# A change to a kernel

A Trainium2 kernel in raw Bass. Each change is traced through the code before it is run; then its result is given, and at the end why.

## The inputs

From the reference program:

~~~python
kernel_name = 'mk_prb_d2_jaxref_r4_4f7185'
~~~

The reference program's inputs, by name, type and shape:

~~~text
L0_attn_x: float32 [16, 512, 256]
L0_attn_Wq: float32 [1024, 256]
L0_attn_Wk: float32 [1024, 256]
L0_attn_Wv: float32 [1024, 256]
L0_attn_Wa: float32 [1024, 256]
L0_attn_ba: float32 [1024]
L0_attn_Wb: float32 [16, 256]
L0_attn_bb: float32 [16]
L0_attn_Wg: float32 [1024, 256]
L0_attn_Wo: float32 [256, 1024]
L0_attn_qcw: float32 [1024, 1, 4]
L0_attn_qcb: float32 [1024]
L0_attn_kcw: float32 [1024, 1, 4]
L0_attn_kcb: float32 [1024]
L0_attn_vcw: float32 [1024, 1, 4]
L0_attn_vcb: float32 [1024]
L0_attn_ln_w: float32 [64]
L0_attn_ln_b: float32 [64]
L0_ffn_W_base: float32 [256, 256]
L0_ffn_b_base: float32 [256]
L0_ffn_gate_W: float32 [10, 256]
L0_ffn_gate_b: float32 [10]
L0_ffn_lora_down: float32 [10, 4, 256]
L0_ffn_lora_up: float32 [10, 256, 4]
L1_attn_w_qkv: float32 [256, 768]
L1_attn_b_qkv: float32 [768]
L1_attn_w_out: float32 [256, 256]
L1_attn_b_out: float32 [256]
L1_ffn_kernel: float32 [256, 256]
L1_ffn_bias: float32 [256]
L1_ffn_a: float32 [256, 16]
L1_ffn_b: float32 [16, 256]
~~~

## The kernel

This version passes the check below. Parts that the changes do not touch are left out, as marked.

~~~python
import numpy as np
import concourse.bass as bass
from concourse import mybir
from contextlib import ExitStack
B, T, HID = 16, 512, 256
H, DK, DV, TAPS = 16, 64, 64, 4
HD = H * DV
C = 16
GB = 8
GROUPS = B // GB
P = GB * C
STEPS = (T // C) * GROUPS
HP = H // 2
MT = 3 * HD // 128
ROW = DV + C
SLOT = DV + 2 * C
E, R = 10, 4
ER = E * R
EPS = 1e-5
F_BANKS = 2
F_START, F_USES, F2_USES = 14, 12, 4
def front1_use(s):
    return 4 * s if isinstance(s, int) and s < 2 else F_START + F_USES * (s - 2)
def cross_use(s):
# ... lines 25 to 36 stand in the diff
Y_BANKS = 3
STATE_AFTER_TAPS = (9, 12, 14, 16)
HALF, TAIL = C // 2, 3
HALF_START, HALF_END = (3, 4), (1, 2)
def token_ops(k):
    w = HALF - 1 - k
    return 1 + (0 if w == 0 else 1 + (w if w <= TAIL else 2))
TOKENS_OPS = sum(token_ops(k) for k in range(HALF))
FIRST_HALF_OPS = HALF_START[0] + TOKENS_OPS + HALF_END[0]
SOLVE_OPS = FIRST_HALF_OPS + HALF_START[1] + TOKENS_OPS + HALF_END[1]
def solved(r):
    return (FIRST_HALF_OPS if r >= HALF else 0) + HALF_START[r // HALF] + sum(map(token_ops, range(r % HALF))) + 1
DECAY_OPS, EB_OPS, ROWS_OPS = HALF + 1, HALF + 2, HALF + 4
def accumulated(r):
    return ROWS_OPS + (1 if r >= HALF else 0) + 3 * (r + 1)
POOL_OPS = accumulated(C - 1)
RSQRT_STEPS = 3
NORM_OPS = 6 + 2 * RSQRT_STEPS
H1, D1 = 16, 16
NT = T // 128
PARTS = 3
PAIRS = [(q, k) for q in range(PARTS) for k in range(PARTS - q)]
ROWS = D1 * len(PAIRS)
QK_TILES = 2 * H1 // 8
RSQRT_MAGIC = float(0x5F3759DF)
ROUND = 1.5 * 2.0 ** 23
f32 = mybir.dt.float32
bf16 = mybir.dt.bfloat16
i32 = mybir.dt.int32
u32 = mybir.dt.uint32
ALU = mybir.AluOpType
ACT = mybir.ActivationFunctionType
AX = mybir.AxisListType
def due(value):
    return not isinstance(value, int) or value > 0
def state_part(u):
    return 2 * (u // 4) + u % 2, u // 2 % 2
def held(engine, passed):
    engine.sem_inc(passed, 1)
def rsqrt_ops(nc, y, v, t, link):
    link(nc.vector.tensor_scalar(t.bitcast(i32), v.bitcast(i32), 1, None, ALU.logical_shift_right))
    link(nc.vector.tensor_scalar(y.bitcast(i32), t.bitcast(i32), -1.0, RSQRT_MAGIC, ALU.mult, ALU.add))
    for _ in range(3):
        link(nc.vector.tensor_tensor(t, y, y, ALU.mult))
        link(nc.vector.tensor_tensor(t, t, v, ALU.mult))
        link(nc.vector.tensor_scalar(t, t, -0.5, 1.5, ALU.mult, ALU.add))
        link(nc.vector.tensor_tensor(y, y, t, ALU.mult))
def dma_of(sems, n, g, ahead, each=16):
    return sems[(g + ahead) % GROUPS], each * (n + (g + ahead) // GROUPS + 1)
def slot_loop(nc, engine, slot, first, last, loop):
    for s in range(first, loop[0]):
        slot(s, (s - s % 2) // 2, s % 2, s, s)
    with nc.Fori(0, (loop[1] - loop[0] + 1) // 2, engines=[engine.engine], hint_back_edge=True) as i:
        for g in range(2):
            slot(2 * i + (loop[0] + g), i + loop[0] // 2, g, loop[0], loop[1])
    for s in range(loop[1] + 1, last + 1):
        slot(s, (s - s % 2) // 2, s % 2, s, s)
def layer0_recurrence(nc, ins, o_dram):
    def dram(name, shape):
        return nc.dram_tensor(name, shape, f32).ap()
    prod_dram = [dram(f"prod_dram{g}", [GB * 4, P, ROW]) for g in range(GROUPS)]
    v_dram = [dram(f"v_dram{g}", [C, GB, H, DV]) for g in range(GROUPS)]
    a_dram = [dram(f"a_dram{g}", [C, GB, H, DV]) for g in range(GROUPS)]
    beta_dram = [dram(f"beta_dram{g}", [GB, H, C]) for g in range(GROUPS)]
    upd_dram = [dram(f"upd_dram{g}", [GB, H, C, DV]) for g in range(GROUPS)]
    e_dram = [dram(f"e_dram{g}", [GB, H, HALF, DV]) for g in range(GROUPS)]
    x_dram = [dram(f"x_dram{g}", [C, GB, H, DV]) for g in range(GROUPS)]
    decay_dram = [dram(f"decay_dram{g}", [2, GB * HP, DV]) for g in range(GROUPS)]
    x = ins["L0_attn_x"]
    with ExitStack() as ctx:
        def sb(name, shape, dt=f32):
            return ctx.enter_context(nc.sbuf_tensor(name, shape, dt))
        def ps(name, shape):
# ... lines 110 to 145 left out
        xk = sb("xk", [128, C, DV])
        sc = sb("sc", [128, 2, HP, 2 * C])
# ... lines 148 to 167 left out
        f_filled, f_freed = sem("f_filled"), sem("f_freed")
# ... lines 169 to 175 left out
        e_wr, xe_in, x_wr, xk_in = ([sem(f"{name}{g}") for g in range(GROUPS)] for name in ("e_wr", "xe_in", "x_wr", "xk_in"))
        a_wr, beta_wr, v_wr, p_wr, qp_in, kp_in, vb_in, ab_in, nb_in, upd_wr, xd_in, dec_wr, db_in, o_wr = (
            [sem(f"{name}{g}") for g in range(GROUPS)] for name in
            ("a_wr", "beta_wr", "v_wr", "p_wr", "qp_in", "kp_in", "vb_in", "ab_in", "nb_in", "upd_wr", "xd_in",
             "dec_wr", "db_in", "o_wr"))
        solve_chain, pool_chain = sem("solve_chain"), sem("pool_chain")
        decayed = sem("decayed")
        sp_passed, pool_passed, pe_passed, dve_passed = map(sem, ("sp_passed", "pool_passed", "pe_passed", "dve_passed"))
        FIRST, LOOP, LAST = -4, (4, STEPS - 5), STEPS
        block = ctx.enter_context(nc.Block())
        def valid(lo, hi):
            return 0 <= lo and hi < STEPS
        def updates(lo, hi):
            return 0 <= lo and hi < STEPS - GROUPS
        @block.sync
        def _(sp):
            for tile, src in (
                (wqkv[:], ins["wqkv"].rearrange("(k p) n -> p k n", p=128)),
                (wa[:], ins["wa"].rearrange("(k p) n -> p k n", p=128)),
                (wbeta[:], ins["wbeta"].rearrange("(k p) n -> p k n", p=128)),
                (ba[:], ins["L0_attn_ba"].rearrange("(a n) -> a n", a=1)),
                (bb[:], ins["L0_attn_bb"].rearrange("(n a) -> n a", a=1)),
                (conv_w[:], ins["conv_w"]),
                (conv_b[:], ins["conv_b"]),
            ):
                sp.dma_start(tile, src).then_inc(consts_in, 16)
            def load_x(n, g):
                src = x[GB * g:GB * g + GB].rearrange("b (n t) c -> n b t c", t=C)
                sp.dma_start(xt[:], src[bass.ds(n, 1)]).then_inc(x_in[g], 16)
            def slot(s, n, g, lo, hi):
                o = 1 - g
                if updates(lo - 1, hi - 1):
                    t = s - 1
                    sp.wait_ge(*dma_of(upd_wr, n, g, -1))
                    held(sp, sp_passed)
                    if due(8 * t):
                        sp.wait_ge(d_filled, 8 * t)
                        held(sp, sp_passed)
                    for b in range(GB):
                        sp.dma_start(xd[C * b:C * b + C, :, b % 2, :],
                                     upd_dram[o][b].rearrange("h t i -> t h i")).then_inc(xd_in[o], 16)
                if valid(lo - 1, hi - 1):
                    sp.wait_ge(pool_chain, POOL_OPS * s)
                    held(sp, sp_passed)
                    dst = o_dram.rearrange("(n t) b h i -> n t b h i", t=C)[:, :, GB * o:GB * o + GB]
                    sp.dma_start(dst[bass.ds(n - 1 + g, 1)].rearrange("o t b h i -> (o b h) t i"), qp[:, o, :, 0:DV]).then_inc(o_wr[o], 16)
                if valid(lo + 1, hi + 1):
                    if due(SOLVE_OPS * s):
                        sp.wait_ge(solve_chain, SOLVE_OPS * s)
                        held(sp, sp_passed)
                    sp.wait_ge(*dma_of(a_wr, n, g, 1))
                    held(sp, sp_passed)
                    sp.dma_start(ab[:, o], a_dram[o].rearrange("t b h i -> (b h) t i")).then_inc(ab_in[o], 16)
                    sp.wait_ge(*dma_of(beta_wr, n, g, 1))
                    held(sp, sp_passed)
                    sp.dma_start(nb[:, o], beta_dram[o].rearrange("b h t -> (b h) t")).then_inc(nb_in[o], 16)
                if updates(lo, hi):
                    sp.wait_ge(pool_chain, POOL_OPS * s + DECAY_OPS)
                    held(sp, sp_passed)
                    if due(dma_of(db_in, n, g, -2, 32)[1]):
                        sp.wait_ge(*dma_of(db_in, n, g, -2, 32))
                        held(sp, sp_passed)
                    sp.dma_start(decay_dram[g].rearrange("two m i -> m two i"), acb[:]).then_inc(dec_wr[g], 16)
                if valid(lo, hi):
                    sp.wait_ge(solve_chain, SOLVE_OPS * s + FIRST_HALF_OPS)
                    held(sp, sp_passed)
                    if due(dma_of(xe_in, n, g, -2, 16 * GB)[1]):
                        sp.wait_ge(*dma_of(xe_in, n, g, -2, 16 * GB))
                        held(sp, sp_passed)
                    sp.dma_start(e_dram[g].rearrange("b h t i -> (b h) t i"), eb[:, 0:HALF]).then_inc(e_wr[g], 16)
                    sp.wait_ge(*dma_of(v_wr, n, g, 0))
                    held(sp, sp_passed)
                    sp.wait_ge(*dma_of(e_wr, n, g, 0))
                    held(sp, sp_passed)
# ... lines 250 to 255 stand in the diff
                    if due(s):
                        sp.wait_ge(decayed, s)
                        held(sp, sp_passed)
# ... lines 259 to 268 stand in the diff
                    held(sp, sp_passed)
                    load_x(n + 2, g)
                if valid(lo + 1, hi + 1):
                    src = prod_dram[o].rearrange("m (h k r) c -> (m h) k r c", h=4, k=2)
                    sp.wait_ge(*dma_of(p_wr, n, g, 1))
                    held(sp, sp_passed)
                    if due(SOLVE_OPS * s):
                        sp.wait_ge(solve_chain, SOLVE_OPS * s + solved(HALF))
                        held(sp, sp_passed)
                    elif valid(lo, hi):
                        sp.wait_ge(solve_chain, solved(HALF))
                        held(sp, sp_passed)
                    sp.dma_start(kp[:], src[:, 0]).then_inc(kp_in[o], 16)
                if updates(lo, hi):
                    sp.wait_ge(solve_chain, SOLVE_OPS * (s + 1))
                    held(sp, sp_passed)
                    if due(dma_of(xd_in, n, g, -2, 16 * GB)[1]):
                        sp.wait_ge(*dma_of(xd_in, n, g, -2, 16 * GB))
                        held(sp, sp_passed)
                    sp.dma_start(upd_dram[g].rearrange("b h t i -> (b h) (t i)"), eb[:]).then_inc(upd_wr[g], 16)
                if valid(lo + 1, hi + 1):
                    sp.wait_ge(*dma_of(v_wr, n, g, 1))
                    held(sp, sp_passed)
                    sp.dma_start(vb[:, o], v_dram[o].rearrange("t b h i -> (b h) t i")).then_inc(vb_in[o], 16)
                    if due(dma_of(o_wr, n, g, -1)[1]):
                        sp.wait_ge(*dma_of(o_wr, n, g, -1))
                        held(sp, sp_passed)
                    sp.dma_start(qp[:, o], src[:, 1]).then_inc(qp_in[o], 16)
                if lo == LAST:
                    for g in range(GROUPS):
                        sp.wait_ge(o_wr[g], 16 * STEPS // GROUPS)
            slot_loop(nc, sp, slot, FIRST, LAST, LOOP)
        @block.gpsimd
        def _(pool):
            nc.gpsimd.memset(ident[:], 0.0).then_inc(ident_done, 1)
            pool.wait_ge(ident_done, 1)
            nc.gpsimd.affine_select(out=ident[:], in_=ident[:], compare_op=ALU.not_equal, fill=1.0, base=0,
                                    pattern=[[-1, 128]], channel_multiplier=1).then_inc(ident_done, 1)
            pool.wait_ge(init_done, 1)
            def scale_values(s, n, g):
                pool.wait_ge(*dma_of(nb_in, n, g, 0))
                pool.wait_ge(*dma_of(vb_in, n, g, 0))
                held(pool, pool_passed)
                nc.gpsimd.tensor_tensor(vb[:, g], vb[:, g], nb[:, g].unsqueeze(2).to_broadcast([128, C, DV]),
                                        ALU.mult).then_inc(values_scaled, 1)
            def slot(s, n, g, lo, hi):
                if valid(lo, hi):
                    outputs(s, n, g, lo, hi)
                if valid(lo + 1, hi + 1):
                    scale_values(s + 1, n + g, 1 - g)
            def outputs(s, n, g, lo, hi):
                base, made = POOL_OPS * s, [0]
                def link(ins, back=0):
                    made[0] += 1
                    ins.then_inc(pool_chain, 1)
                    pool.wait_ge(pool_chain, base + made[0] - back)
                pool.wait_ge(*dma_of(ab_in, n, g, 0))
                if updates(lo - 1, hi - 1):
                    pool.wait_ge(*dma_of(upd_wr, n, g, -1))
                if due(SOLVE_OPS * s):
                    pool.wait_ge(solve_chain, SOLVE_OPS * s)
                held(pool, pool_passed)
                ebs = eb[:].rearrange("p (h t) i -> p h t i", h=2)
                abs_ = ab[:, g].rearrange("p (h t) i -> p h t i", h=2)
                link(nc.gpsimd.tensor_copy(ebs[:, :, HALF - 2], abs_[:, :, HALF - 1]))
                for r in range(HALF - 3, -1, -1):
                    link(nc.gpsimd.tensor_tensor(ebs[:, :, r], ebs[:, :, r + 1], abs_[:, :, r + 1], ALU.mult))
                link(nc.gpsimd.tensor_tensor(acs[:], ebs[:, :, 0], abs_[:, :, 0], ALU.mult))
                if updates(lo - 1, hi - 1):
                    pool.wait_ge(*dma_of(dec_wr, n, g, -1))
                link(nc.gpsimd.tensor_tensor(acb[:], acs[:, 0], acs[:, 1], ALU.mult))
                held(pool, pool_passed)
                link(nc.gpsimd.memset(ebs[:, :, HALF - 1], 1.0))
# ... lines 342 to 348 left out
                for r in range(C):
                    if r == HALF:
                        pool.wait_ge(*dma_of(xk_in, n, g, 0))
                        rest = qp[:, g, HALF:C, 0:DV]
                        held(pool, pool_passed)
                        link(nc.gpsimd.tensor_tensor(rest, rest, xk[:, HALF:C], ALU.add))
# ... lines 355 to 365 left out
        def _(pe):
# ... lines 367 to 369 left out
            def use(first, k):
                if due(first + k - F_BANKS + 1):
                    pe.wait_ge(f_freed, first + k - F_BANKS + 1)
                return f_bank[k % F_BANKS]
            def update(s, n, g, pairs):
                if pairs[0] == 0:
                    pe.wait_ge(f_freed, front2_use(s) + 2)
                    pe.wait_ge(*dma_of(xd_in, n, g, 0, 16 * GB))
                for p in pairs:
                    if due(8 * s + 2 * p):
                        pe.wait_ge(d_freed, 8 * s + 2 * p)
                    held(pe, pe_passed)
                    last = [None, None]
                    for k in range(4):
                        for par in range(2):
                            for e in range(2):
                                q, hh = state_part(2 * p + e)
                                h = 2 * (4 * hh + k) + par
                                last[e] = nc.tensor.matmul(d_bank[e][64 * par:64 * par + 64, 128 * k:128 * k + 128],
                                                           kt[32 * q:32 * q + 32, g, DK * h:DK * h + DK],
                                                           xd[32 * q:32 * q + 32, h, :, :], start=True, stop=True)
                    for mm in last:
                        mm.then_inc(d_filled, 1)
            def front2(s, n, g):
                for j in range(4):
                    bank = use(front2_use(s), j)
                    pe.wait_ge(silu_done, CONV_BANKS * s + j + 3)
                    for i in range(4):
                        mm = nc.tensor.transpose(bank[:, 128 * i:128 * i + 128], z[:, 4 * j + i, :], ident[:])
                    mm.then_inc(f_filled, 1)
            def products(s, n, g):
                if due(8 * (s - 1)):
                    pe.wait_ge(d_freed, 8 * (s - 1))
                pe.wait_ge(silu_done, CONV_BANKS * s + 5)
                for b in range(GB):
                    if due(8 * s + b - 1):
                        pe.wait_ge(p_freed, 8 * s + b - 1)
                    held(pe, pe_passed)
                    for hq in range(4):
                        for hpo in range(2):
                            for par in range(2):
                                at_ = 32 * (2 * hpo + par)
                                slot_ = st[g][64 * par:64 * par + 64, b, 2 * hq + hpo, :]
                                mm = nc.tensor.matmul(p_bank[b % 2][at_:at_ + 32, ROW * hq:ROW * hq + ROW],
                                                      slot_[:, DV:DV + 2 * C], slot_[:, 0:ROW], start=True, stop=True)
                    mm.then_inc(p_filled, 1)
            def transposed(s, g):
                bank = use(front1_use(s), 0)
                pe.wait_ge(xn_ready, s + 1)
                for k in range(2):
                    mm = nc.tensor.transpose(bank[:, 128 * k:128 * k + 128], xn[:, 128 * k:128 * k + 128], ident[:])
                mm.then_inc(f_filled, 1)
                pe.wait_ge(f_freed, front1_use(s) + 1)
            def gate(s, g, j):
                bank = use(front1_use(s), 1 + j)
                for k in range(2):
                    nc.tensor.matmul(bank[:], xnT[:, g, k, :], wa[:, k, 512 * j:512 * j + 512], start=k == 0, stop=False)
                nc.tensor.matmul(bank[:], ones[:], ba[:, 512 * j:512 * j + 512], start=False, stop=True).then_inc(f_filled, 1)
            def betas(s, g):
                bank = use(front1_use(s), 3)
                for k in range(2):
                    mm = nc.tensor.matmul(bank[0:H, 0:P], wbeta[:, k, :], xnT[:, g, k, :], start=k == 0, stop=k == 1)
                mm.then_inc(f_filled, 1)
            def scores(s, g):
                pe.wait_ge(keys_placed, s + 1)
                banks = [use(scores_use(s), par) for par in range(2)]
                held(pe, pe_passed)
                for hp in range(HP):
                    for par in range(2):
                        for q in range(4):
                            later = st[g][64 * par:64 * par + 64, 2 * q:2 * q + 2, hp, DV:DV + 2 * C]
                            mm = nc.tensor.matmul(banks[par][32 * q:32 * q + 32, 2 * C * hp:2 * C * hp + 2 * C],
                                                  z[64 * par:64 * par + 64, hp, 2 * C * q:2 * C * q + 2 * C],
                                                  later.rearrange("p b (k u t) -> p u b k t", k=2, u=2)[:, 1],
                                                  start=True, stop=True)
                        if hp == HP - 1:
                            mm.then_inc(f_filled, 1)
            def cross(s, n, g):
                pe.wait_ge(*dma_of(xe_in, n, g, 0, 16 * GB))
                for u in range(2):
                    bank = use(cross_use(s), u)
                    held(pe, pe_passed)
                    for k in range(HP):
                        h = HP * u + k
                        for q in range(4):
                            mm = nc.tensor.matmul(bank[32 * q:32 * q + 32, DV * k:DV * k + DV],
                                                  sc[32 * q:32 * q + 32, h % 2, h // 2, :],
                                                  xe[32 * q:32 * q + 32, DV * h:DV * h + DV], start=True, stop=True)
                    mm.then_inc(f_filled, 1)
            def project(s, g, j):
                if j < 2:
                    if due(8 * s):
                        pe.wait_ge(p_freed, 8 * s)
                elif j == 2:
                    if due(CONV_BANKS * s):
                        pe.wait_ge(silu_done, CONV_BANKS * s)
                else:
                    pe.wait_ge(silu_done, CONV_BANKS * s + j - 2)
                held(pe, pe_passed)
                bank = conv_bank(j)
                for i in range(4):
                    m = 4 * j + i
                    for k in range(2):
                        mm = nc.tensor.matmul(bank[:, 128 * i:128 * i + 128], wqkv[:, k, 128 * m:128 * m + 128],
                                              xnT[:, g, k, :], start=k == 0, stop=k == 1)
                mm.then_inc(c_filled, 1)
            def slot(s, n, g, lo, hi):
                front, ahead, state = valid(lo + 1, hi + 1), valid(lo + 2, hi + 2), updates(lo - 1, hi - 1)
                before = s - 1, n - 1 + g, 1 - g
                if front:
                    project(s + 1, 1 - g, 2)
                if ahead:
                    transposed(s + 2, g)
                    gate(s + 2, g, 0)
                if front:
                    project(s + 1, 1 - g, 3)
                if ahead:
                    gate(s + 2, g, 1)
                if front:
                    project(s + 1, 1 - g, 4)
                if state:
                    update(*before, (0,))
                if front:
                    project(s + 1, 1 - g, 5)
                if ahead:
                    betas(s + 2, g)
                if state:
                    update(*before, (1,))
                if valid(lo, hi):
                    cross(s, n, g)
                if state:
# ... lines 501 to 511 stand in the diff
            act.wait_ge(consts_in, 16 * 7)
            act.wait_ge(init_done, 1)
            def filled(first, k):
                act.wait_ge(f_filled, first + k + 1)
                return f_bank[k % F_BANKS]
            def evict(s, g, j):
                act.wait_ge(c_filled, CONV_BANKS * s + j + 1)
                bank = conv_bank(j)
                now = bank.rearrange("p (m b t) -> p m b t", m=4, b=GB)
                rows = y[:, j % Y_BANKS]
                nc.scalar.activation(rows[:, :, :, 0:TAPS - 1], halo[:, g, 4 * j:4 * j + 4], ACT.Copy).then_inc(halo_done, 1)
                act.wait_ge(halo_done, CONV_BANKS * s + j + 1)
                nc.scalar.activation(halo[:, g, 4 * j:4 * j + 4], now[:, :, :, C - TAPS + 1:], ACT.Copy)
                nc.scalar.activation(rows[:, :, :, TAPS - 1:], now, ACT.Copy).then_inc(y_copied, 1)
                act.wait_ge(y_copied, CONV_BANKS * s + j + 1)
                for i in range(4):
                    m = 4 * j + i
                    last = nc.scalar.activation(bank[:, 128 * i:128 * i + 128], bank[:, 128 * i:128 * i + 128], ACT.Identity,
                                                bias=conv_b[:, m:m + 1], scale=conv_w[:, m, TAPS - 1:TAPS])
                last.then_inc(z_started, 1)
            def silu(s, g, j):
                act.wait_ge(conv_chain, CONV_OPS * s + CONV_OPS // CONV_BANKS * (j + 1))
# ... lines 534 to 540 stand in the diff
                                         bank.rearrange("p (h b t) -> p b h t", h=4, b=GB), ACT.Silu).then_inc(silu_done, 1)
                else:
                    nc.scalar.activation(z[:, 4 * j - 8:4 * j - 4, :], bank.rearrange("p (h t) -> p h t", h=4),
                                         ACT.Silu).then_inc(silu_done, 1)
            def place_keys(s, g):
                act.wait_ge(silu_done, CONV_BANKS * s + 4)
                if due(8 * (s - 1)):
                    act.wait_ge(p_filled, 8 * (s - 1))
                nc.scalar.activation(st[g][:, :, :, DV:DV + C], z[:, 0:HP, :].rearrange("p h (b t) -> p b h t", b=GB),
                                     ACT.Copy, scale=float(DK) ** -0.5).then_inc(keys_placed, 1)
            def front2(s, n, g):
                if due(8 * (s - 1)):
                    act.wait_ge(d_filled, 8 * (s - 1))
                if due(dma_of(v_wr, n, g, -1)[1]):
                    act.wait_ge(*dma_of(v_wr, n, g, -1))
                for j in range(4):
                    bank = filled(front2_use(s), j)
                    dst = kt[:, g] if j < 2 else vt
                    nc.scalar.activation(dst[:, 512 * (j % 2):512 * (j % 2) + 512], bank[:], ACT.Copy,
                                         scale=float(DK) ** -0.5 if j < 2 else 1.0).then_inc(f_freed, 1)
                act.wait_ge(f_freed, front2_use(s) + F2_USES)
                if due(dma_of(vb_in, n, g, -2)[1]):
                    act.wait_ge(*dma_of(vb_in, n, g, -2))
                act.dma_start(v_dram[g].rearrange("t b h i -> b t (h i)"), vt[:]).then_inc(v_wr[g], 16)
            def masked_scores(s, g):
                for par in range(2):
                    bank = filled(scores_use(s), par)
                    at_ = bank[:, 0:2 * C * HP].rearrange("p (h c) -> p h c", h=HP)
                    for b in range(2):
                        last = nc.scalar.activation(sc[:, par, :, C * b:C * b + C], at_[:, :, C * b:C * b + C], ACT.Copy,
                                                    scale=batch_mask[:, b:b + 1])
                    last.then_inc(f_freed, 1)
            def crossed(s, n, g):
                act.wait_ge(*dma_of(p_wr, n, g, 0))
                if due(dma_of(x_wr, n, g, -1)[1]):
                    act.wait_ge(*dma_of(x_wr, n, g, -1))
                for u in range(2):
                    bank = filled(cross_use(s), u)
                    nc.scalar.activation(xo[:, 512 * u:512 * u + 512], bank[:], ACT.Copy).then_inc(f_freed, 1)
                act.wait_ge(f_freed, cross_use(s) + 2)
                if due(dma_of(xk_in, n, g, -2)[1]):
                    act.wait_ge(*dma_of(xk_in, n, g, -2))
                act.dma_start(x_dram[g].rearrange("t b h i -> b t (h i)"), xo).then_inc(x_wr[g], 16)
            def products(s, n, g):
                if due(dma_of(x_wr, n, g, -1)[1]):
                    act.wait_ge(*dma_of(p_wr, n, g, -1))
                    act.wait_ge(*dma_of(x_wr, n, g, -1))
                for b in range(GB):
                    act.wait_ge(p_filled, 8 * s + b + 1)
                    nc.scalar.activation(prod[:, b, :], p_bank[b % 2][:, 0:4 * ROW], ACT.Copy).then_inc(p_freed, 1)
                act.wait_ge(p_freed, 8 * s + 8)
                if due(dma_of(qp_in, n, g, -2)[1]):
                    act.wait_ge(*dma_of(qp_in, n, g, -2))
                if due(dma_of(kp_in, n, g, -2)[1]):
                    act.wait_ge(*dma_of(kp_in, n, g, -2))
                act.dma_start(prod_dram[g].rearrange("m p c -> p m c"), prod[:].rearrange("p b (q c) -> p (b q) c", c=ROW)).then_inc(p_wr[g], 16)
            def transposed(s, g):
                bank = filled(front1_use(s), 0)
                nc.scalar.activation(xnT[:, g].rearrange("p k t -> p (k t)"), bank[:, 0:2 * P], ACT.Copy).then_inc(f_freed, 1)
            def gates(s, n, g):
                if due(dma_of(a_wr, n, g, -1)[1]):
                    act.wait_ge(*dma_of(a_wr, n, g, -1))
                for j in range(2):
                    bank = filled(front1_use(s), 1 + j)
                    nc.scalar.activation(at[:, 512 * j:512 * j + 512], bank[:], ACT.Sigmoid).then_inc(f_freed, 1)
                act.wait_ge(f_freed, front1_use(s) + 3)
                if due(dma_of(ab_in, n, g, -2)[1]):
                    act.wait_ge(*dma_of(ab_in, n, g, -2))
                act.dma_start(a_dram[g].rearrange("t b h i -> b t (h i)"), at[:]).then_inc(a_wr[g], 16)
            def betas(s, n, g):
                bank = filled(front1_use(s), 3)
                if due(dma_of(beta_wr, n, g, -1)[1]):
                    act.wait_ge(*dma_of(beta_wr, n, g, -1))
                nc.scalar.activation(bt[:], bank[0:H, 0:P], ACT.Sigmoid, bias=bb[:]).then_inc(f_freed, 1)
                act.wait_ge(f_freed, front1_use(s) + 4)
                nc.scalar.activation(bt[:], bt[:], ACT.Copy, scale=-1.0).then_inc(bneg_done, 1)
                act.wait_ge(bneg_done, s + 1)
                if due(dma_of(nb_in, n, g, -2)[1]):
                    act.wait_ge(*dma_of(nb_in, n, g, -2))
                act.dma_start(beta_dram[g].rearrange("b h t -> h b t"), bt[:].rearrange("h (b t) -> h b t", b=GB)).then_inc(beta_wr[g], 16)
            def slot(s, n, g, lo, hi):
                front, ahead, state = valid(lo + 1, hi + 1), valid(lo + 2, hi + 2), updates(lo - 1, hi - 1)
                if front:
                    evict(s + 1, 1 - g, 2)
# ... lines 625 to 636 stand in the diff
                if valid(lo, hi):
# ... lines 638 to 650 stand in the diff
            for g in range(2):
                nc.vector.memset(st[g][:, :, :, 0:DV], 0.0)
            nc.vector.memset(xd[:], 0.0)
            nc.vector.memset(vt[:], 0.0)
            dve.wait_ge(ident_done, 2)
            own = ident[:].rearrange("p (q b u r) -> p b u q r", q=4, b=2, u=2)
            nc.vector.tensor_reduce(batch_mask[:], own[:, :, 0], AX.XY, ALU.add).then_inc(norm_chain, 1)
            dve.wait_ge(norm_chain, 1)
            nc.vector.tensor_scalar(batch_mask[:], batch_mask[:], float(DK) ** -0.5, None, ALU.mult)
            nc.vector.memset(ones[:], 1.0)
            nc.vector.memset(halo[:], 0.0).then_inc(init_done, 1)
            dve.wait_ge(consts_in, 16 * 7)
            dve.wait_ge(init_done, 1)
            def conv(s, k):
                j, tap = k // (TAPS - 1), k % (TAPS - 1)
                if tap == 0:
                    dve.wait_ge(z_started, CONV_BANKS * s + j + 1)
                for i in range(4):
                    m = 4 * j + i
                    if tap:
                        dve.wait_ge(conv_chain, CONV_OPS * s + 4 * k + i - 3)
                    zz = conv_bank(j)[:, 128 * i:128 * i + 128].rearrange("p (b t) -> p b t", b=GB)
                    nc.vector.scalar_tensor_tensor(
                        out=zz, in0=y[:, j % Y_BANKS, i, :, tap:tap + C], scalar=conv_w[:, m, tap:tap + 1], in1=zz,
                        op0=ALU.mult, op1=ALU.add).then_inc(conv_chain, 1)
            def decay(s, n, g):
                dve.wait_ge(*dma_of(db_in, n, g, 0, 32))
                dve.wait_ge(p_filled, 8 * (s + 1))
                sv = st[g][:, :, :, 0:DV]
                nc.vector.tensor_tensor(sv.rearrange("p b h i -> p (b h) i"), sv.rearrange("p b h i -> p (b h) i"), db[:],
                                        ALU.mult).then_inc(decayed, 1)
            def state(s, g, u):
                q, hh = state_part(u)
                if u == 0:
                    dve.wait_ge(decayed, s + 1)
                dve.wait_ge(d_filled, 8 * s + u + 1)
                part = st[g][:, 2 * q:2 * q + 2, 4 * hh:4 * hh + 4, 0:DV]
                nc.vector.tensor_tensor(part, d_bank[u % 2][:].rearrange("p (h b i) -> p b h i", h=4, b=2), part,
                                        ALU.add).then_inc(d_freed, 1)
            def norm(s, n, g, meanwhile):
                base, made = NORM_OPS * s + 1, [0]
                def link(ins):
                    made[0] += 1
                    ins.then_inc(norm_chain, 1)
                    meanwhile()
                    dve.wait_ge(norm_chain, base + made[0])
                dve.wait_ge(x_in[g], 16 * (n + 1))
                link(nc.vector.bn_stats(bst[:], xt[:]))
                held(dve, dve_passed)
                link(nc.vector.bn_aggr(mv[:], bst[:]))
                link(nc.vector.tensor_scalar(var[:], mv[:, 1:2], EPS, None, ALU.add))
                link(nc.vector.tensor_scalar(mhalf[:], mv[:, 1:2], EPS, -0.5, ALU.add, ALU.mult))
                link(nc.vector.tensor_scalar(rstmp[:].bitcast(i32), var[:].bitcast(i32), 1, None, ALU.logical_shift_right))
                link(nc.vector.tensor_scalar(rs[:].bitcast(i32), rstmp[:].bitcast(i32), -1.0, RSQRT_MAGIC, ALU.mult, ALU.add))
                for _ in range(RSQRT_STEPS):
                    link(nc.vector.tensor_scalar(rstmp[:], rs[:], rs[:], mhalf[:], ALU.mult, ALU.mult))
                    link(nc.vector.tensor_scalar(rs[:], rstmp[:], 1.5, rs[:], ALU.add, ALU.mult))
                if due(s):
                    dve.wait_ge(f_filled, front1_use(s - 1) + 1)
                nc.vector.tensor_scalar(xn[:], xt[:], mv[:, 0:1], rs[:], ALU.subtract, ALU.mult).then_inc(xn_ready, 1)
            def half(s, n, g, later):
                base, made = SOLVE_OPS * s + FIRST_HALF_OPS * later, [0]
                t0 = HALF * later
                def link(ins, back=0):
                    made[0] += 1
                    ins.then_inc(solve_chain, 1)
                    dve.wait_ge(solve_chain, base + made[0] - back)
                if later:
                    dve.wait_ge(*dma_of(xk_in, n, g, 0))
                    dve.wait_ge(pool_chain, POOL_OPS * s + ROWS_OPS)
                    link(nc.vector.tensor_tensor(kp[:, t0, 0:DV], kp[:, t0, 0:DV], xk[:, 0], ALU.add), 1)
                    link(nc.vector.tensor_tensor(rows_bank[:, 1:HALF], kp[:, t0 + 1:C, 0:DV], xk[:, 1:HALF], ALU.add), 1)
                else:
# ... lines 724 to 762 left out
            def slot(s, n, g, lo, hi):
                update, front, now = updates(lo - 1, hi - 1), valid(lo + 1, hi + 1), valid(lo, hi)
                if front:
# ... lines 766 to 772 left out
                def between_halves():
                    k = next(groups, None)
                    if k is not None and front:
# ... lines 776 to 779 left out
                if valid(lo + 3, hi + 3):
# ... lines 781 to 829 left out
        self.before = [0] * WORK_BANKS if not attention else [first[k] + full[k] * b for k in range(WORK_BANKS)]
# ... lines 831 to 840 left out
def layer0_end_and_layer1(nc, ins, o_dram, out):
    x = ins["L0_attn_x"]
    part_dram = [nc.dram_tensor(f"part_dram{m}", [PARTS, D1, 8, T], bf16).ap() for m in range(QK_TILES)]
    with ExitStack() as ctx:
# ... lines 845 to 948 left out
        sp_passed, pe_passed, dve_passed = map(sem, ("sp_passed2", "pe_passed2", "dve_passed2"))
# ... lines 950 to 959 left out
        def _(sp):
# ... lines 961 to 981 left out
            def write_parts(m, done):
                sp.wait_ge(parts_ready, done + m + 1)
                held(sp, sp_passed)
                for c in range(PARTS):
                    sp.dma_start(part_dram[m][c].rearrange("d h t -> h d t"), parts[:, m, c, :]).then_inc(part_wr[m], 16)
            def read_stack(m, b):
                sp.wait_ge(part_wr[m], 16 * PARTS * (b + 2))
                held(sp, sp_passed)
# ... lines 990 to 999 left out
            def body(b, turn, attention, tiles_, more):
                def load(bt, j):
                    if due(NT * bt + j - 1):
                        sp.wait_ge(xn2_chain, x1_stats(bt, j - 2))
                    held(sp, sp_passed)
# ... lines 1005 to 1045 left out
        def _(pe):
# ... lines 1047 to 1056 left out
            def body(b, turn, attention, tiles_, more):
# ... lines 1058 to 1067 left out
                def scores(j, which):
                    for n in which:
                        t, h = n // 4, 4 * j + n % 4
                        bank, filled = place("score", j, n)
                        if due(freed_before("score", j, n)[1]):
                            pe.wait_ge(*freed_before("score", j, n))
                        nc.tensor.matmul(bank[:], qs[0:ROWS, h, 128 * t:128 * t + 128], ks[0:ROWS, h, :],
                                         start=True, stop=True).then_inc(filled, 1)
# ... lines 1076 to 1165 left out
                if attention:
# ... lines 1167 to 1170 left out
                    scores(0, range(4 * NT))
                    maxima(0)
                for j in range(NT):
# ... lines 1174 to 1179 left out
                    for half in range(HALVES):
                        if attention:
# ... lines 1182 to 1184 left out
                            if j + 1 < NT:
                                scores(j + 1, scores_in(half))
# ... lines 1187 to 1343 left out
        def _(dve):
# ... lines 1345 to 1385 left out
            def body(b, turn, attention, tiles_, more):
# ... lines 1387 to 1396 left out
                def scores(j, which):
                    for n in which:
                        bank, freed = place("score", j, n)
                        dve.wait_ge(*filled("score", j, n))
                        nc.vector.tensor_reduce(nmax[:, n:n + 1], bank[:], AX.X, ALU.max, negate=True).then_inc(freed, 1)
# ... lines 1402 to 1498 left out
                if attention:
                    for use in PROJECTIONS:
                        project(*use)
                    scores(0, range(4 * NT))
# ... lines 1503 to 1506 left out
                for j in range(NT):
                    if attention and j:
                        join(j - 1)
                    for half in range(HALVES):
                        if attention and j + 1 < NT:
                            scores(j + 1, scores_in(half))
# ... lines 1513 to 1595 left out
~~~

## The check

Each version is built for the chip and then run in the instruction-level simulator with its race detector on. The run must end, and the outputs must be finite and agree with the reference within bounds. A version can fail by a data race, a semaphore race, a deadlock, NaN or inf, wrong values, a read of memory that it has not written, or a refusal by the build. The simulator fills memory that was never written with NaN and refuses most reads of bytes that still belong to an earlier tile.

## Change 1, to the kernel above

~~~diff
--- before.py
+++ after.py
@@ -25,12 +25,12 @@
     if isinstance(s, int) and s >= STEPS - 2:
         return F_START + F_USES * (STEPS - 2) + (8 if s == STEPS - 1 else 0)
     return F_START + F_USES * s + 4
-def scores_use(s):
+def front2_use(s):
     if isinstance(s, int) and s == 0:
         return 8
     return F_START + F_USES * (s - 1) + (2 if isinstance(s, int) and s == STEPS - 1 else 6)
-def front2_use(s):
-    return scores_use(s) + 2
+def scores_use(s):
+    return front2_use(s) + F2_USES
 CONV_BANKS = MT // 4
 CONV_OPS = MT * (TAPS - 1)
 TAP_GROUPS = CONV_BANKS * (TAPS - 1)
@@ -250,6 +250,10 @@
                     for b in range(GB):
                         sp.dma_start(xe[C * b:C * b + HALF].rearrange("t (h i) -> t h i", h=H),
                                      e_dram[g][b].rearrange("h t i -> t h i")).then_inc(xe_in[g], 16)
+                if valid(lo, hi):
+                    sp.wait_ge(*dma_of(x_wr, n, g, 0))
+                    held(sp, sp_passed)
+                    sp.dma_start(xk[:], x_dram[g].rearrange("t b h i -> (b h) t i")).then_inc(xk_in[g], 16)
                 if updates(lo, hi):
                     sp.wait_ge(*dma_of(dec_wr, n, g, 0))
                     held(sp, sp_passed)
@@ -259,10 +263,6 @@
                     for par in range(2):
                         rows = decay_dram[g][par:par + 1].to_broadcast([64, GB * HP, DV])
                         sp.dma_start(db[64 * par:64 * par + 64], rows).then_inc(db_in[g], 16)
-                if valid(lo, hi):
-                    sp.wait_ge(*dma_of(x_wr, n, g, 0))
-                    held(sp, sp_passed)
-                    sp.dma_start(xk[:], x_dram[g].rearrange("t b h i -> (b h) t i")).then_inc(xk_in[g], 16)
                 if valid(lo + 4, hi + 4):
                     if due(s + 4):
                         sp.wait_ge(xn_ready, s + 4)
@@ -501,11 +501,12 @@
                     update(*before, (2, 3))
                 if front:
                     products(s + 1, n + g, 1 - g)
-                    scores(s + 1, 1 - g)
                     front2(s + 1, n + g, 1 - g)
                 if ahead:
                     for j in range(2):
                         project(s + 2, g, j)
+                if front:
+                    scores(s + 1, 1 - g)
             slot_loop(nc, pe, slot, FIRST, LAST, LOOP)
         @block.scalar
         def _(act):
@@ -534,7 +535,7 @@
                 if j == 0 and due(8 * (s - 1)):
                     act.wait_ge(p_filled, 8 * (s - 1))
                 if j == 2 and due(s):
-                    act.wait_ge(f_filled, front2_use(s - 1) + F2_USES)
+                    act.wait_ge(f_filled, scores_use(s - 1) + 2)
                 bank = conv_bank(j)
                 if j < 2:
                     nc.scalar.activation(st[g][:, :, 4 * j:4 * j + 4, DV + C:DV + 2 * C],
@@ -625,12 +626,15 @@
                 if ahead:
                     transposed(s + 2, g)
                 if front:
-                    for j in range(3, CONV_BANKS):
-                        silu(s + 1, 1 - g, j - 3)
-                        evict(s + 1, 1 - g, j)
+                    for j in range(3):
+                        silu(s + 1, 1 - g, j)
+                        if j < 2:
+                            evict(s + 1, 1 - g, j + 3)
                 if ahead:
                     gates(s + 2, n + 1, g)
                     betas(s + 2, n + 1, g)
+                if front:
+                    evict(s + 1, 1 - g, 5)
                 if front:
                     silu(s + 1, 1 - g, 3)
                     place_keys(s + 1, 1 - g)
@@ -638,13 +642,14 @@
                     crossed(s, n, g)
                 if front:
                     silu(s + 1, 1 - g, 4)
+                    silu(s + 1, 1 - g, 5)
                     products(s + 1, n + g, 1 - g)
-                    silu(s + 1, 1 - g, 5)
-                    masked_scores(s + 1, 1 - g)
                     front2(s + 1, n + g, 1 - g)
                 if ahead:
                     for j in range(2):
                         evict(s + 2, g, j)
+                if front:
+                    masked_scores(s + 1, 1 - g)
             slot_loop(nc, act, slot, FIRST, LAST, LOOP)
         @block.vector
         def _(dve):
~~~

### Trace

1. The hunks, in order.
- Numbering: `front2_use` takes the old base (8, or `F_START + F_USES*(s-1)` plus 6 or 2), and `scores_use = front2_use + F2_USES`. This changes the wait values on `f_filled` and `f_freed`.
- Sync queue: the `xk` load (`x_wr` to `xk_in`) now precedes the `dec_wr`/`db` load.
- PE slot: `scores(s+1)` moves behind `front2(s+1)` and behind `project(s+2, g, 0..1)`.
- `silu`, j == 2: waits `f_filled >= scores_use(s-1)+2`. It guards `z`.
- ACT slot, first part: `silu(2)` moves before `gates`, and `evict(5)` moves behind `betas`.
- ACT slot, second part: `silu(5)` moves before `products`, and `masked_scores` goes last, after the `evict` calls of s+2.

2. Numbering of bank uses. `STEPS` = 32*2 = 64.
- Slot -2: front1(0) takes uses 0..3.
- Slot -1: front1(1) takes 4..7, front2(0) takes 8..11, scores(0) takes 12..13. Slot 0 starts at 14 = `F_START`.
- Middle slot s: front1(s+2) takes 14+12s..+3, cross(s) +4..5, front2(s+1) +6..9, scores(s+1) +10..11.
- Slot 62 (no front1): cross(62) takes 758..759, front2(63) takes 760..763, scores(63) takes 764..765.
- Slot 63: `cross_use(63)` = 14+744+8 = 766.
The numbers are dense and match the issue order on both PE and ACT. All group starts are even, so bank parity agrees as well.

3. `z` reuse. Scores read `z[.., hp, ..]` for hp 0..7, which `silu` j = 2 and 3 overwrite for the next step. The new wait `scores_use(s-1)+2` covers the scores. PE matmuls complete in program order, so the earlier front2 transposes are covered too. `silu` j = 4, 5 follow on the same strict FIFO engine.

4. `st[g]` reuse. Does `silu(s, j=0)` overwrite queries that scores(s-2) still reads? Its own wait, `p_filled >= 8*(s-1)`, covers only products(s-2), and scores now come later. However, `silu(s-1, j=2)` ran before it on ACT with the wait `scores_use(s-2)+2`, so the order exists. `place_keys` is later still.

5. Conv banks. `conv_bank` is left out; the waits of `project` suggest a rotation of three banks, two of them shared with `p_bank`. `evict(3)`, `evict(4)` and `evict(5)` still follow silu 0, 1 and 2, so `y[:, j % 3]` is free each time. PE `products` waits `silu_done >= 6s+5`, satisfied by silu 4. `project(s+2, 0..1)` waits `p_freed >= 8(s+2)`, given by ACT `products`. No loss there.

6. Can the new orders lock PE against ACT?
- `project(5)` needs silu 2, now before `gates`. Silu 2 needs scores(s), from the previous slot.
- PE `betas` needs gate 0 freed, and ACT `gates` precedes ACT `betas`. `evict(5)` comes after both.
- PE `front2` needs the ACT `front2` evictions, which lie after ACT `products`. PE products precede it.
- `project(s+2, ..)` precedes `scores(s+1)` on PE, and `evict(s+2, ..)` precedes `masked_scores(s+1)` on ACT. These match.
No cycle shows.

7. Sync queue. `xk` now waits `x_wr(s)` ahead of the `db` load for step s. `x_wr(s)` needs ACT `crossed(s)`, hence silu 3 and the DVE taps of j = 3. A lock would need DVE to run `decay(s)` in slot s before those taps. The DVE slot body is left out, so the position of `decay` cannot be checked. `kp`, which waits on the later half, is still after `xk`.

8. `sc`, the moved producer. ACT `masked_scores(s)` writes `sc[:, par, ...]` and increments `f_freed` once per par. PE `cross(s)` reads `sc[32*q:32*q+32, h % 2, h // 2, :]`, both parities, already for u = 0. Its waits are `xe_in` and `use(cross_use(s), u)`, which gives `f_freed >= cross_use(s)+u-1`. Does that cover par 1?
- Middle slot: cross starts at 14+12s+4, so it waits 14+12s+3. Scores(s) were fully freed at 14+12s. Covered.
- Slot 62: cross starts at 758 and waits 757. Scores(62) are uses 756 and 757, and par 1 is freed only at count 758. The use wait is one short. In this slot, though, `front` holds: PE `project(63, .., 3)` waits `silu_done` for silu(63, 0), which ACT issues after `masked_scores(62)` in its FIFO. That orders it.
- Slot 63: cross starts at 766 and u = 0 waits 765. Scores(63) are uses 764 and 765: par 0 brings the count to 765, par 1 to 766. The wait can pass with par 1 unfinished.

9. Another edge for slot 63? `front` is false (64 is not valid) and so is `ahead`. PE runs only `update(62, ...)` for pairs 0 and 1 before cross. But `updates(lo-1, hi-1)` asks 62 < `STEPS - GROUPS` = 62, which is false, so even those do not run. ACT runs `masked_scores(63)` last in slot 62, and in slot 63 only `crossed(63)`, which waits for cross itself. After the par 1 activations, ACT makes no increment other than `f_freed` 766.
The `xe_in(63)` route comes through `e_wr`, `solve_chain`, `v_wr` and the loads fed by `p_wr`. Its visible ACT sources, the DMAs of `products(63)` and `front2(63)`, are issued before `masked_scores(63)`. Part of `half` is left out, but no ACT increment after par 1 exists for it to wait on.

10. The same place in the old numbering: scores(63) were 760..761 and front2(63) 762..765, so waiting 765 covered both pars. The move removed four uses that stood between the producer and that wait. For u = 1 the wait is 766, which is enough. Only u = 0 with odd h, reading `sc[:, 1]`, is exposed.

11. Bank conflict there? Use 766 goes to `f_bank[0]`, last read by par 0 of scores (use 764), freed at 765. The PSUM side is ordered, so the fault lies in SBUF `sc`.

12. Weighing. The forecast is a data race at the tail: PE `cross(63)`, u = 0, reads `sc[:, 1]` with nothing ordering it after the ACT writes of `masked_scores(63)`. In time the writes probably land long before `xe_in`, so values would likely be right, but a detector that follows semaphores should report it. The Sync reorder in step 7 is a lesser, unprovable risk of deadlock.

Verdict before the run: it fails with a data race (chance of passing: 10 in 100).

### Result

The version failed with a data race.

~~~text
RaceCondition: Single-core race (core 0)
READ(sc) without proper synchronization with prior op WRITE(sc) which is Activation instruction #4924, but this READ is only synchronized with Activation instructions through #4923.
Prior Instruction I-8804 : ACT Activation wait:S[f_filled]>=766 out=[dt.float32@sc_set+256:[[512, 128], [32, 8], [1, 16]]] in=[dt.float32@f_bank1_set:[[512, 128], [32, 8], [1, 16]], 0, dt.float32@batch_mask_set:[[2, 128], [1, 1]], 0] func=ActivationFunctionType.Copy 
Current Instruction I-7138 :  PE Matmult out=[dt.float32@f_bank0_set+64:[[512, 32], [1, 64]]] in=[dt.float32@vt_set+64:[[1024, 32], [1, 64]], dt.float32@sc_set+256:[[512, 32], [1, 32]]] start_tensor_calc=True stop_tensor_calc=True tile_size=(32, 32) tile_position=(0, 0) 
~~~

## Trying a fix

Step 8 found it. Use 766 waits only for f_freed 765, which par 0 reaches. Activation #4924 (I-8804, f_filled>=766, sc_set+256) is par 1; I-7138 reads sc_set+256 for h = 1 into f_bank0_set+64, ordered only through #4923.

~~~diff
--- before.py
+++ after.py
@@ -446,4 +446,5 @@
                             mm.then_inc(f_filled, 1)
             def cross(s, n, g):
+                pe.wait_ge(f_freed, scores_use(s) + 2)
                 pe.wait_ge(*dma_of(xe_in, n, g, 0, 16 * GB))
                 for u in range(2):
~~~

The wait asks for 766 at step 63, 758 at step 62 and 14 + 12s in the middle, so both parities of sc are written first. ACT alone raises f_freed, and masked_scores(s) stands one slot earlier than cross(s), so no cycle arises. The remaining risk is a fault near the end that the race hid, or a limit on adjacent waits; update already places three before held. Chance of passing: 92 in 100.

The patched version passed the check.

The run confirms that the added wait cures the race and that nothing behind it fails the check; the patched version was not run on a chip. No line of the change is undone. In middle slots the later `use` wait already asks for more, 14+12s+3. At step 62 the new wait asks for 758 where the `use` wait of u = 0 asks for 757, but the `silu_done` wait named in step 8 already gives that order. At step 63 only the u = 0 matmuls are held back further, until par 1 is freed. No other printed place needs the same wait.

## Why change 1 failed

A bank-free wait on the increment of an ACT activation covers other data that ACT writes only when that activation is that data's last producer or a later one. This follows from `use` and the message. Before the change scores(63) were uses 760 and 761, so the wait of 765 at use 766 covered both parities through the four front2 uses in between.

The Trainium skill's architecture page says engines synchronize only through semaphores and calls unsynced access a real hazard, so a chip is exposed too. Wrong values there: not run.

The trace in hindsight. The trace's forecast was right, by the true cause: step 8 found the short wait and step 9 looked for another edge and found none. Recounted, the numbers in steps 2 and 8 hold. Step 1 is wrong where it says that `silu(2)` moves before `gates`, and step 6 repeats it with "now before `gates`". The old loop `for j in range(3, CONV_BANKS)` already ran silu 0, 1 and 2 ahead of `gates`, so in that part only `evict(5)` moved. The forecast does not rest on it.

Step 5 guessed the rotation behind `conv_bank`, and steps 7 and 9 rested partly on left-out DVE lines. The pass of the patched version settles, for the simulator, step 7's deadlock doubt about the `xk` order, which that version keeps. Step 12's claim that values would likely be right was not tested by itself.

To carry over. When a change renumbers or reorders uses of a rotating bank, recount at the shortened last slots whether each bank-free wait still covers a producer of other data, here `sc`, since its margin may have come only from uses placed in between.
